# A change to a kernel

A Trainium2 kernel in Tile. Each change is traced through the code before it is run; then its result is given, and at the end why.

## The inputs

From the reference program:

~~~python
kernel_name = 'mk_adj_preln_d4_adj_128_3893f7'
~~~

The reference program's inputs, by name, type and shape:

~~~text
x: float32 [2708, 128]
adj: float32 [2708, 2708]
L1_gnn_msg_w: float32 [128, 256]
L1_gnn_msg_b: float32 [128]
L1_gnn_upd_w: float32 [128, 256]
L1_gnn_upd_b: float32 [128]
L1_gnn_ln_w: float32 [128]
L1_gnn_ln_b: float32 [128]
L2_gnn_W_msg: float32 [128, 128]
L2_gnn_b_msg: float32 [128]
L2_gnn_W_ih: float32 [384, 128]
L2_gnn_W_hh: float32 [384, 128]
L2_gnn_b_ih: float32 [384]
L2_gnn_b_hh: float32 [384]
L3_gnn_ff0_w: float32 [2, 128, 128]
L3_gnn_ff1_w: float32 [2, 128, 128]
L3_gnn_attn_w: float32 [2, 256]
L3_gnn_g1: float32 [128]
L3_gnn_b1: float32 [128]
L3_gnn_g2: float32 [128]
L3_gnn_b2: float32 [128]
~~~

## The kernel

This version passes the check below. Parts that the changes do not touch are left out, as marked.

~~~python
from contextlib import ExitStack
import concourse.bass as bass
import concourse.tile as tile
from concourse import mybir
from concourse._compat import with_exitstack
from concourse.masks import make_identity
F32 = mybir.dt.float32
BF16 = mybir.dt.bfloat16
AF = mybir.ActivationFunctionType
ALU = mybir.AluOpType
AX = mybir.AxisListType
U16 = mybir.dt.uint16
I32 = mybir.dt.int32
U8 = mybir.dt.uint8
PSUM = bass.MemoryType.PSUM
P = 128
N = 2708
D = 128
NT = (N + P - 1) // P
FULL = N // P
TAIL = N - FULL * P
CH = 512
CHUNKS = [(c, min(CH, N - c)) for c in range(0, N, CH)]
HALF = N // 2
EPS = 1e-5
MASKED = -1e30
FMAX = 3.4028234663852886e38
JB = 124
NB = (N + JB - 1) // JB
S = 8
E = P
GROUPS = [(t, min(4, NT - t)) for t in range(0, NT, 4)]
LIMIT = 30.0
def size(t):
    return min(P, N - t * P)
def width(b):
    return min(JB, N - b * JB)
@with_exitstack
def listed_layers(ctx: ExitStack, tc: tile.TileContext, x, adj, w, out, flag):
    nc = tc.nc
    const = ctx.enter_context(tc.tile_pool(name="const", bufs=1))
    small = ctx.enter_context(tc.tile_pool(name="small", bufs=3))
    dram = ctx.enter_context(tc.tile_pool(name="dram", bufs=1, space=bass.MemoryType.DRAM))
    wdram = ctx.enter_context(tc.tile_pool(name="wdram", bufs=2, space=bass.MemoryType.DRAM))
    ps = ctx.enter_context(tc.tile_pool(name="ps", bufs=2, space=PSUM))
    def bank(name):
        return ps.tile([P, CH], F32, tag="ps", name=name)
    xs = const.tile([P, NT, D], F32, name="xs")
    h = const.tile([P, NT, D], F32, name="hs")
    adjT = dram.tile([P, NT, N], F32, name="adjT")
    nc.vector.memset(xs[:, NT - 1, :], 0.0)
    nc.sync.dma_start(xs[:, 0:4, :], x[0 : 4 * P, :].rearrange("(t p) d -> p t d", p=P))
    def load_rest():
        for t, k in GROUPS[1:-1]:
            nc.sync.dma_start(xs[:, t : t + k, :], x[t * P : (t + k) * P, :].rearrange("(t p) d -> p t d", p=P))
        nc.sync.dma_start(xs[:, FULL - 1, :], x[(FULL - 1) * P : FULL * P, :])
        nc.sync.dma_start(xs[0:TAIL, FULL, :], x[FULL * P : N, :])
    ident = const.tile([P, P], F32, name="ident")
    make_identity(nc, ident)
    def load(pool, name, shape=None):
        t = pool.tile(list(shape or w[name].shape), F32, name=name)
        nc.sync.dma_start(t, w[name])
        return t
    def load_columns(pool, name):
        k = w[name].shape[0] // P
        t = pool.tile([P, k], F32, name=name)
        nc.sync.dma_start(t, w[name].rearrange("(k p) -> p k", p=P), allow_slow_non_contiguous=True)
        return t
    def load_rows(pool, name):
        t = pool.tile([P, w[name].shape[0]], F32, name=name)
        nc.sync.dma_start(t, w[name].partition_broadcast(P))
        return t
    minus_half = const.tile([P, NT], F32, name="minus_half")
    nc.vector.memset(minus_half, -0.5)
    def moments(src, name, pool=small):
        k = len(src)
        st = pool.tile([P, k, 6], F32, name=name + "_st")
        mv = pool.tile([P, k, 2], F32, name=name + "_mv")
        r = pool.tile([P, 4, k], F32, name=name + "_r")
        for q in range(k):
            nc.vector.bn_stats(st[:, q, :], src[q])
            nc.vector.bn_aggr(mv[:, q, :], st[:, q, :])
        nc.vector.tensor_scalar(r[:, 3, :], mv[:, :, 1], EPS, None, ALU.add)
        nc.gpsimd.tensor_tensor(r[:, 0, :], r[:, 3, :], minus_half[:, 0:k], ALU.pow)
        return mv, r
    def factors(mv, r):
        rstd, shift, tmp, ve = (r[:, q, :] for q in range(4))
        nc.vector.tensor_tensor(tmp, rstd, rstd, ALU.mult)
        nc.vector.tensor_tensor(tmp, tmp, ve, ALU.mult)
        nc.vector.tensor_scalar(tmp, tmp, -0.5, 1.5, ALU.mult, ALU.add)
        nc.vector.tensor_tensor(rstd, rstd, tmp, ALU.mult)
        nc.vector.scalar_tensor_tensor(shift, mv[:, :, 0], -1.0, rstd, op0=ALU.mult, op1=ALU.mult)
        return rstd, shift
    def scale_rows(dst, src, rstd, shift, func):
        for q in range(len(src)):
            nc.scalar.activation(dst[q], src[q], func, bias=shift[:, q : q + 1], scale=rstd[:, q : q + 1])
    def tiles_of(v, t, k):
        return [v[:, t + q, :] for q in range(k)]
    def normalise(dst, src, t, k, func, name):
        rows = tiles_of(src, t, k)
        scale_rows(tiles_of(dst, t, k), rows, *factors(*moments(rows, name)), func)
    def span(t, k):
        return t * P, min(k * P, N - t * P)
    def turn(dst, p, rows, k, first=0, copy=None):
        for q in range(k):
            m = size(first + q)
            nc.tensor.transpose(p[:, q * P : q * P + m], rows(q)[0:m, :], ident[0:m, 0:m])
        n = span(first, k)[1]
        (copy or nc.vector.tensor_copy)(dst, p[:, 0:n])
    normalise(h, xs, 0, 4, AF.Relu, "n0")
    late = ctx.enter_context(tc.tile_pool(name="late", bufs=1))
    lists = ExitStack()
    keep = lists.enter_context(tc.tile_pool(name="keep", bufs=1))
    val = keep.tile([P, NT, NB, S], F32, name="val")
    col = keep.tile([P, NT, NB, S], U16, name="col")
    own = keep.tile([P, NT], F32, name="own")
    total = keep.tile([P, NT], F32, name="total")
    inv = keep.tile([P, NT], F32, name="inv_deg")
    HB = NB // 2
    HP = 8
    R = 4
    C = 4 * S + R + 1
    count = keep.tile([P, P], F32, name="count")
    nc.gpsimd.iota(count, [[1, P]], base=0, channel_multiplier=0, allow_small_or_imprecise_dtypes=True)
    count_h = keep.tile([P, P], BF16, name="count_h")
    nc.gpsimd.tensor_copy(count_h, count)
    ident_h = keep.tile([P, P], BF16, name="ident_h")
    nc.gpsimd.tensor_copy(ident_h, ident)
    part = keep.tile([P, 1], F32, name="part")
    nc.gpsimd.iota(part, [[0, 1]], base=0, channel_multiplier=1, allow_small_or_imprecise_dtypes=True)
    before = keep.tile([P, P], BF16, name="before")
    nc.gpsimd.tensor_scalar(before, count, part, None, ALU.is_gt)
    ends4 = keep.tile([P, NB, R], BF16, name="ends4")
    rows_n = keep.tile([P, NT, NB], BF16, name="rows_n")
    ends = keep.tile([P, NT, NB], BF16, name="ends")
    some4 = keep.tile([P, 4, NB, S], BF16, name="some4")
    later = keep.tile([P, NB, E], BF16, name="later")
    nc.gpsimd.memset(later, 0.0)
    xb = [keep.tile([P, NB, C], BF16, name=f"xb{q}") for q in range(2)]
    for q in range(2):
        nc.gpsimd.tensor_copy(xb[q][:, :, 4 * S : 4 * S + R], part.unsqueeze(1).to_broadcast([P, NB, R]))
    LATER = NT - 2
    AT_ONCE = 3
# ... lines 144 to 146 left out
    sumT = keep.tile([D, N], F32, name="hT1")
    hT = sumT
    with tc.tile_pool(name="l0c", bufs=1) as fix:
        offdiag = fix.tile([P, P], F32, name="offdiag")
        nc.vector.tensor_scalar(offdiag, ident, -1.0, 1.0, ALU.mult, ALU.add)
        sums = fix.tile([P, NT, len(GROUPS)], F32, name="sums")
        nc.gpsimd.memset(sums, 1.0)
        RT = NT - 4
        flat = fix.tile([P, 4, RT], F32, name="flat")
        shifts, ve, rstd, tmp = (flat[:, q, :] for q in range(4))
        def sum_rows(pool):
            for t in range(4, NT):
                junk = pool.tile([P, D], F32, name="junk")
                nc.scalar.activation(junk, xs[:, t, :], AF.Copy, accum_out=shifts[:, t - 4 : t - 3])
            nc.gpsimd.tensor_scalar(shifts, shifts, -1.0 / D, None, ALU.mult)
        def sum_squares(pool):
            for t in range(4, NT):
                junk = pool.tile([P, D], F32, name="junk")
# ... lines 165 to 174 left out
        def normal_rows(g):
            t, k = GROUPS[g]
            scale_rows(tiles_of(h, t, k), tiles_of(xs, t, k), rstd[:, t - 4 :], shifts[:, t - 4 :], AF.Relu)
        with (
            tc.tile_pool(name="l0", bufs=2) as rows,
            tc.tile_pool(name="l0k", bufs=2) as pool,
            tc.tile_pool(name="l0t", bufs=8) as turned,
            tc.tile_pool(name="l0p", bufs=1, space=PSUM) as acc,
        ):
            accs = [acc.tile([P, CH], F32, name=f"acc{c}") for c in range(len(CHUNKS))]
            sets, marks = {}, {}
            def load_row_tile(n):
                gi, q, m = n // 4, n % 4, size(n)
                if q == 0:
                    sets[gi] = rows.tile([P, 4, N], F32, name="a")
                if m < P:
                    nc.gpsimd.memset(sets[gi][:, q, :], 0.0)
                nc.sync.dma_start(sets[gi][0:m, q, :], adj[n * P : n * P + m, :])
            def list_row_tile(n):
# ... lines 194 to 199 left out
                near = pool.tile([P, 3 * JB], F32, name="near")
# ... lines 201 to 204 left out
                marks[n] = pool.tile([P, P], F32, name="dg")
                nc.gpsimd.tensor_tensor(marks[n][:, 0:m], a[:, d0 : d0 + m], ident[:, 0:m], ALU.mult)
                def block(b):
                    if b0 <= b <= b1:
                        return near[:, b * JB - c0 : b * JB - c0 + width(b)]
                    return a[:, b * JB : b * JB + width(b)]
# ... lines 211 to 219 left out
            def sign_sums(n):
                m = size(n)
                sign = pool.tile([P, N], BF16, name="sign")
                nc.scalar.activation(sign, sets[n // 4][:, n % 4, :], AF.Sign, accum_out=total[:, n : n + 1])
                dg = marks.pop(n)[:, 0:m]
                nc.scalar.activation(dg, dg, AF.Copy, accum_out=own[:, n : n + 1])
            def aggregate_rows(n, ci):
                c, cw = CHUNKS[ci]
                m = size(n)
                nc.tensor.matmul(
                    accs[ci][:, 0:cw], h[0:m, n, :], sets[n // 4][0:m, n % 4, c : c + cw],
                    start=(n == 0), stop=(n == NT - 1),
                )
            def turn_blocks(gi, j):
# ... lines 234 to 242 left out
                aT = turned.tile([P, CH], F32, name="aT")
                nc.scalar.activation(aT[0:k, 0:iw], p[0:k, 0:iw], AF.Copy, accum_out=sums[0:k, j, gi : gi + 1])
                nc.sync.dma_start(adjT[0:k, j, i0 : i0 + iw], aT[0:k, 0:iw])
            with tc.manual_schedule():
# ... lines 247 to 250 left out
                for gi, (g0, gk) in enumerate(GROUPS):
# ... lines 252 to 262 left out
                    for j in range(NT):
# ... lines 264 to 274 left out
                        if gi > 0 and j % 4 == 3 and j < 16 and g0 + 4 + j // 4 < NT:
                            load_row_tile(g0 + 4 + j // 4)
                        if j == NT - 2 and gi + 1 < len(GROUPS):
                            normal_rows(gi + 1)
                nc.vector.tensor_scalar(some4, val[:, 0:4, :, :], 0.0, None, ALU.is_gt)
                with nc.allow_low_precision("counts up to 8"):
                    nc.vector.reduce_sum(rows_n[:, 0:4, :], some4, AX.X)
                for ci, (c, cw) in enumerate(CHUNKS):
                    copy = nc.vector.tensor_copy if ci % 2 == 0 else nc.scalar.copy
                    copy(sumT[:, c : c + cw], accs[ci][:, 0:cw])
        deg = fix.tile([P, 3, NT], F32, name="deg")
        dsum, lim, fin = (deg[:, q, :] for q in range(3))
        nc.vector.reduce_sum(dsum, sums, AX.X)
        nc.vector.reciprocal(inv, dsum)
        nc.vector.tensor_scalar(lim, inv, FMAX, -FMAX, ALU.min, ALU.max)
        nc.vector.tensor_tensor(fin, lim, inv, ALU.is_equal)
        nc.vector.tensor_tensor(inv, lim, fin, ALU.mult)
# ... lines 292 to 296 left out
    gate_b = late.tile([P, 2], F32, name="gate_b")
    half_b = late.tile([P, 1], F32, name="half_b")
    NX = 2 * D + 4
    w_x = late.tile([P, NX], F32, name="w_x")
    def late_weights():
        nc.vector.tensor_tensor(gate_b, b_ih[:, 0:2], b_hh[:, 0:2], ALU.add)
        nc.vector.tensor_scalar(gate_b, gate_b, 0.5, None, ALU.mult)
        nc.vector.tensor_scalar(half_b, b_hh[:, 2:3], 0.5, None, ALU.mult)
        nc.vector.tensor_copy(w_x[:, 0 : 2 * D], ff0T)
        for k in range(2):
            p = bank("p_w")[:, 0:2]
            nc.tensor.matmul(p, ff0[:, k, :], attn[:, 2 * k : 2 * k + 2], start=True, stop=True)
            nc.vector.tensor_copy(w_x[:, 2 * D + k : 2 * D + k + 1], p[:, 1:2])
            nc.vector.tensor_copy(w_x[:, 2 * D + 2 + k : 2 * D + 3 + k], p[:, 0:1])
    with (
        tc.tile_pool(name="l1c", bufs=1) as fix,
        tc.tile_pool(name="l1i", bufs=2) as work,
        tc.tile_pool(name="l1w", bufs=1) as once,
        tc.tile_pool(name="l1s", bufs=4) as selpool,
        tc.tile_pool(name="l1b", bufs=3) as three,
        tc.tile_pool(name="l1q", bufs=2) as putpool,
        tc.tile_pool(name="l1y", bufs=2, space=PSUM) as ypool,
        tc.tile_pool(name="l1m", bufs=2, space=PSUM) as mpool,
        tc.tile_pool(name="l1p", bufs=1, space=PSUM) as acc,
        tc.tile_pool(name="l1r", bufs=1, space=PSUM) as rpool,
    ):
        msg_wT, upd_wT = load(fix, "msg_wT"), load(fix, "upd_wT")
        upd_b, ln_w, ln_b = load_rows(fix, "upd_b"), load_rows(fix, "ln_w"), load_rows(fix, "ln_b")
        msg_b = load_rows(fix, "msg_b")
        src_self = fix.tile([P, 2, D], F32, name="src_self")
        nc.vector.tensor_copy(src_self[:, 0, :], msg_wT[:, 0, :])
        nc.vector.tensor_tensor(src_self[:, 1, :], msg_wT[:, 0, :], msg_wT[:, 1, :], ALU.add)
        d3 = fix.tile([P, NB, 3, D], BF16, name="d3")
        def split(dst, src, rest):
            nc.scalar.copy(dst[0], src)
            nc.vector.tensor_tensor(rest, src, dst[0], ALU.subtract)
            nc.scalar.copy(dst[1], rest)
            nc.gpsimd.tensor_tensor(dst[2], rest, dst[1], ALU.subtract)
        state = {}
        def count_rows(t):
            some = work.tile([P, NB, S], BF16, name="some")
            nc.vector.tensor_scalar(some, val[:, t, :, :], 0.0, None, ALU.is_gt)
            with nc.allow_low_precision("counts up to 8"):
                nc.vector.reduce_sum(rows_n[:, t, :], some, AX.X)
        def compare(dst, numbers, op):
            nc.vector.tensor_tensor(
                dst.rearrange("p b (x r) -> p b x r", r=R),
                count_h.rearrange("p (x r) -> p x r", r=R).unsqueeze(1).to_broadcast([P, NB, P // R, R]),
                numbers.unsqueeze(2).to_broadcast([P, NB, P // R, R]),
                op,
            )
        def load_late(t):
            units = late_blocks[(t - 1) * AT_ONCE : t * AT_ONCE] if t > 0 else []
            if not units:
                return
            cols = work.tile([P, AT_ONCE, JB], F32, name="cols_a")
            state["late", t] = []
            for i, (n, b) in enumerate(units):
                m, k = size(n), width(b)
                nc.sync.dma_start(cols[0:m, i, 0:k], adj[n * P : n * P + m, b * JB : b * JB + k])
                state["late", t].append((n, b, cols[0:m, i, 0:k]))
        def list_late(t):
            units = state.pop(("late", t), [])
            for n, b, a in units:
                nc.vector.max(val[0 : size(n), n, b, :], a)
            for n, b, a in units:
                nc.vector.max_index(col[0 : size(n), n, b, :], val[0 : size(n), n, b, :], a)
        def rank(t):
            p = rpool.tile([P, CH], F32, tag="r", name="p_r")
            nc.tensor.matmul(p[:, 0:NB], before, rows_n[:, t, :], start=True, stop=True)
            nc.vector.tensor_copy(ends[:, t, :], p[:, 0:NB])
            nc.vector.tensor_copy(ends4, p[:, 0:NB].unsqueeze(2).to_broadcast([P, NB, R]))
        def describe(t):
            x = xb[t % 2]
            rest = once.tile([P, NB, S], F32, name="v_r")
            split([x[:, :, q * S : (q + 1) * S] for q in range(3)], val[:, t, :, :], rest)
            nc.gpsimd.tensor_copy(x[:, :, 3 * S : 4 * S], col[:, t, :, :])
            nc.gpsimd.tensor_copy(x[:, :, C - 1], ends[:, t, :])
        def select_rows(t):
            sel = selpool.tile([P, NB, E], BF16, name="sel")
            compare(sel, ends4, ALU.is_ge)
            nc.sync.dma_start(later[0:112, :, :], sel[1:113, :, :])
            nc.sync.dma_start(later[112 : P - 1, :, :], sel[113:P, :, :])
            state[t] = dict(sel=sel, ys=[])
        def finish_rows(t):
            sel = state[t]["sel"]
            nc.vector.tensor_tensor(sel, sel, later, ALU.subtract)
        def fetch(t, half):
            st = state[t]
            if half == 0:
                st["lead"] = work.tile([P, NB, 2 * R], BF16, name="lead")
            y = ypool.tile([P, HB, C], F32, name="y")
            for b in range(HB):
                bb = half * HB + b
                nc.tensor.matmul(y[:, b, :], st["sel"][:, bb, :], xb[t % 2][:, bb, :], start=True, stop=True)
            nc.scalar.copy(
                st["lead"][:, half * HB : (half + 1) * HB, 0 : R + 1], y[:, :, 4 * S : C]
            )
            st["ys"].append(y)
        def place(t):
            st = state[t]
            lead = st["lead"]
            slot = work.tile([P, NB], F32, name="slot")
            nc.vector.tensor_scalar(slot, lead[:, :, R], part, -1.0, ALU.subtract, ALU.mult)
            hot = once.tile([P, NB, S], F32, name="hot")
# ... lines 402 to 407 left out
            picked = once.tile([P, NB, 4, S], F32, name="picked")
            for half, y in enumerate(st.pop("ys")):
                bs = slice(half * HB, (half + 1) * HB)
                nc.vector.tensor_tensor(
                    picked[:, bs, :, :],
                    y[:, :, 0 : 4 * S].rearrange("p b (q s) -> p b q s", s=S),
                    hot[:, bs, :].unsqueeze(2).to_broadcast([P, HB, 4, S]),
                    ALU.mult,
                )
            value = work.tile([P, NB], F32, name="value")
            where = work.tile([P, NB], BF16, name="where")
            with nc.allow_low_precision("column numbers"):
                nc.vector.tensor_reduce(where, picked[:, :, 3, :], AX.X, ALU.max)
            nc.vector.reduce_sum(value, picked[:, :, 0:3, :], AX.XY)
            mine = work.tile([P, NB, P], BF16, name="mine")
            compare(mine, lead[:, :, 0:R], ALU.is_equal)
            st["value"], st["where"], st["mine"] = value, where, mine
        def put_values(t):
            st = state[t]
            for q, n in enumerate((HP, NB - HP)):
                st["put", q] = putpool.tile([P, n, P], F32, name=f"put{q}")
            for b in range(HP):
                nc.gpsimd.tensor_scalar(
                    st["put", 0][:, b, :], st["mine"][:, b, :], st["value"][:, b : b + 1], None, ALU.mult
                )
        def put_more(t, k):
            st = state[t]
            for b in range(HP + (NB - HP) * (k - 1) // (GB - 1), HP + (NB - HP) * k // (GB - 1)):
                nc.scalar.activation(
                    st["put", 1][:, b - HP, :], st["mine"][:, b, :], AF.Identity, scale=st["value"][:, b : b + 1]
                )
        def pass_on(t):
            st = state[t]
            p = rpool.tile([P, 2 * CH], BF16, tag="r", name="p_w")
            nc.tensor.transpose(p[0:NB, 0:E], st.pop("where"), ident_h)
            turned = work.tile([NB, E], BF16, name="where_T")
            nc.scalar.copy(turned, p[0:NB, 0:E])
            passed = wdram.tile([NB, E], BF16, name="passed")
            nc.sync.dma_start(passed, turned)
            st["spread"] = once.tile([P, NB, E], BF16, name="spread")
            nc.sync.dma_start(
                st["spread"].rearrange("p b e -> p (b e)"), passed.rearrange("b e -> (b e)").partition_broadcast(P)
            )
        def columns(t):
            st = state[t]
            st["cols"] = work.tile([P, NB, E], BF16, name="cols")
            nc.vector.tensor_scalar(st["cols"], st.pop("spread"), part, None, ALU.is_equal)
        own_rows, aggs = {}, {}
        def sources(k):
            p = rpool.tile([P, CH], F32, tag="r", name="p_s")
            pv = p.rearrange("p (t c d) -> p t c d", t=2, c=2)
            sb = once.tile([P, 2, 2, D], F32, name="sb")
# ... lines 460 to 469 left out
            if m == P:
                bv = msg_b.unsqueeze(1).unsqueeze(1).to_broadcast([P, 2, 2, D])
                nc.vector.tensor_tensor(sb, pv, bv, ALU.add)
            else:
                for q in range(2):
                    mq = size(2 * k + q)
                    nc.vector.tensor_tensor(sb[0:mq, q, :, :], pv[0:mq, q, :, :], bv[0:mq, :, :], ALU.add)
            s3 = three.tile([P, 3, 2, D], BF16, name="s3")
            rest = once.tile([P, 2, D], F32, name="s_r")
            split([s3[:, q, :, :] for q in range(3)], sb[:, :, 0, :], rest)
            gs = three.tile([P, 2, D], F32, name="gs")
# ... lines 481 to 485 left out
        def combine(t, k):
# ... lines 487 to 490 left out
            p = mpool.tile([P, 4, D], F32, name="p_m")
# ... lines 492 to 502 left out
        def activate(t, k):
            n = min(4, NB - 4 * k)
            g = three.tile([P, 4, D], F32, name="g1")
            nc.scalar.activation(g[:, 0:n, :], state[t].pop(("p", k))[:, 0:n, :], AF.Gelu)
            state[t]["g", k] = g
        def gather(t, k):
            st = state[t]
            m = size(t)
            if k == 0 and t % 4 == 0:
                aggs[t // 4] = acc.tile([P, 4, P], F32, name="agg1")
            agg = aggs[t // 4][:, t % 4, 0:m]
            g = st.pop(("g", k))
            for b in range(4 * k, min(4 * k + 4, NB)):
                put = (st["put", 0][:, b, 0:m] if b < HP else st["put", 1][:, b - HP, 0:m])
                nc.tensor.matmul(agg, g[:, b - 4 * k, :], put, start=(b == 0), stop=False)
        def close_tile(t):
# ... lines 519 to 524 left out
            if t == first + k - 1:
                p = aggs[g]
                aggs[g] = once.tile([D, 4, P], F32, name="aggT")
# ... lines 528 to 532 left out
        STEPS = 8
        ups = {}
        def update(g, step):
            t, k = GROUPS[g]
            if step == 0:
                u = work.tile([P, 4, D], F32, name="u1")
                p = rpool.tile([P, CH], F32, tag="r", name="p_u")
# ... lines 540 to 573 left out
        def updates(t):
            for g, (first, k) in enumerate(GROUPS):
                step = t - (first + k + 1)
                if 0 <= step < STEPS:
                    update(g, step)
        GB = (NB + 3) // 4
# ... lines 580 to 625 left out
        def spread_sums(g):
            t, k = GROUPS[g]
            p = mpool.tile([P, 4, D], F32, name="p_m")
            for q in range(k):
                m = size(t + q)
                nc.tensor.transpose(p[0:m, q, :], sumT[:, (t + q) * P : (t + q) * P + m], ident)
            state["p", g] = p
        def enter(g):
            t, k = GROUPS[g]
            p = state.pop(("p", g))
            for q in range(k):
                m = size(t + q)
                nc.vector.scalar_tensor_tensor(
                    xs[0:m, t + q, :], p[0:m, q, :], inv[0:m, t + q : t + q + 1], xs[0:m, t + q, :],
                    op0=ALU.mult, op1=ALU.add,
                )
            state["m", g] = moments(tiles_of(xs, t, k), "n1")
        def rows(g):
            t, k = GROUPS[g]
            scale_rows(tiles_of(h, t, k), tiles_of(xs, t, k), *factors(*state.pop(("m", g))), AF.Relu)
        def turn_rows(g):
            t, k = GROUPS[g]
            c, n = span(t, k)
            turn(hT[:, c : c + n], bank("p_h1"), lambda q: h[:, t + q, :], k, t, nc.scalar.copy)
        def blocks_of(g):
            return 4 * g, min(4, NB - 4 * g)
# ... lines 652 to 666 left out
        def split_destinations(g):
            rest = once.tile([P, 4, D], F32, tag="sb", name="d_r")
            for src, dst, q0, q1, k in state.pop(("d", g)):
                r = rest[0:k, q0:q1, :]
                nc.vector.tensor_tensor(r, src, dst[0], ALU.subtract)
                nc.scalar.copy(dst[1], r)
                nc.gpsimd.tensor_tensor(dst[2], r, dst[1], ALU.subtract)
        def fetch_both(t):
            for half in range(2):
                fetch(t, half)
        def put_rest(t):
            for k in range(1, GB):
                put_more(t, k)
# ... lines 680 to 693 left out
            def fourth():
                split_destinations(4)
                destinations(5)
            def fifth():
                split_destinations(5)
                put_values(1)
# ... lines 700 to 704 left out
        lost = fix.tile([P, 3, NT], F32, name="lost1")
        nc.vector.reduce_sum(lost[:, 0, :], rows_n, AX.X)
        nc.vector.tensor_scalar(lost[:, 1, :], own, 0.0, None, ALU.is_gt)
        nc.vector.tensor_scalar(lost[:, 2, :], own, 0.0, None, ALU.is_lt)
        nc.vector.tensor_tensor(lost[:, 0, :], lost[:, 0, :], lost[:, 1, :], ALU.add)
        nc.vector.tensor_tensor(lost[:, 0, :], lost[:, 0, :], lost[:, 2, :], ALU.subtract)
        nc.vector.tensor_tensor(lost[:, 0, :], lost[:, 0, :], total, ALU.not_equal)
        nc.vector.reduce_sum(flag, lost[:, 0, :], AX.X)
        over = fix.tile([P, 2], F32, name="over1")
        many = once.tile([P, NT, NB], BF16, tag="picked", name="many")
        nc.vector.tensor_tensor(many, ends, rows_n, ALU.add)
        nc.vector.tensor_scalar(many, many, float(E), None, ALU.is_gt)
        nc.vector.reduce_sum(over[:, 0:1], many, AX.XY)
        nc.vector.tensor_scalar(many, val[:, :, :, S - 1], 0.0, None, ALU.is_gt)
        nc.vector.reduce_sum(over[:, 1:2], many, AX.XY)
        for q in range(2):
            nc.vector.tensor_tensor(flag, flag, over[:, q : q + 1], ALU.add)
    lists.close()
    l3 = ctx.enter_context(tc.tile_pool(name="l3", bufs=1))
    h3 = l3.tile([P, NT, D], F32, name="h3")
    mask = l3.tile([P, NT, N], U8, name="mask")
    hv = l3.tile([P, NT, 2, D + 1], F32, name="hv")
    lift = l3.tile([P, NT, 2], F32, name="lift")
    row = l3.tile([P, 2, N], F32, name="row")
    score = l3.tile([P, NT, 4], F32, name="score")
    nc.gpsimd.memset(score[:, NT - 1, :], 0.0)
    ident_8 = l3.tile([P, P], U8, name="ident_8")
    nc.vector.tensor_copy(ident_8, ident)
    PIECE = 5
    RUNS = ((0, 3), (3, 8), (11, 8), (19, 3))
    MOST = 8
    accs = ctx.enter_context(tc.tile_pool(name="l23p", bufs=1, space=PSUM))
    clock = [0.0]
    following = []
    def follow(steps):
        following.append([steps, clock[0]])
    def spend(units):
        clock[0] += units
    def advance():
        for f in list(following):
            while f[1] <= clock[0]:
                wait = next(f[0], None)
                if wait is None:
                    following.remove(f)
                    break
                f[1] = clock[0] + wait
    ready = set()
    def weigh(run, unit, pool):
        c, n = span(*run)
        j, k = divmod(unit, 2)
        kj = size(j)
        wt = pool.tile([P, n], F32, name="wt")
        nc.vector.scalar_tensor_tensor(
            wt[0:kj, :], row[0:kj, k, c : c + n], lift[0:kj, j, k : k + 1], mask[0:kj, j, c : c + n],
            op0=ALU.max, op1=ALU.mult,
        )
        return wt
    def products(run, numbers, pool, ahead, before=None):
        banks = None
        wts = []
        units = 2 * NT
        touched = set()
        for u in range(units + ahead):
            if u < units:
                while u // 2 not in ready:
                    spend(0.5)
                    advance()
                wts.append(weigh(run, u, pool))
            v = u - ahead
            if v < 0:
                continue
            if v == 0:
                if before:
                    before()
                banks = banks_of(run, numbers)
            r0, rn = run
            j, k = divmod(v, 2)
            kj = size(j)
            wt = wts[v]
            for q in range(rn):
                m = size(r0 + q)
                s = k * rn + q
                nc.tensor.matmul(
                    banks[s // 3][0:m, s % 3, :], wt[0:kj, q * P : q * P + m], hv[0:kj, j, k, :],
# ... lines 789 to 792 left out
            advance()
        return banks
    def banks_of(run, numbers):
        return [
            accs.tile([P, CH], F32, tag=f"acc{b}", name="att")[:, 0 : 3 * (D + 1)].rearrange("p (s d) -> p s d", s=3)
            for b in numbers[0 : (2 * run[1] + 2) // 3]
        ]
    def in_place(run, banks):
        r0, rn = run
        sums = [banks[s // 3][:, s % 3, :] for s in range(2 * rn)]
        inv3 = out_pool.tile([P, 2 * MOST], F32, name="inv3")
        for k in range(2):
            for q0, q1 in ((0, rn - 1), (rn - 1, rn)):
                m, s = size(r0 + q1 - 1), k * rn
                if q1 > q0:
                    nc.vector.reciprocal(
                        inv3[0:m, s + q0 : s + q1], banks[s // 3][0:m, (s + q0) % 3 : (s + q1 - 1) % 3 + 1, D]
                    )
        return sums, inv3, False
    def evacuate(run, banks):
        r0, rn = run
        res = out_pool.tile([P, 2 * MOST, D + 1], F32, name="res")
        inv3 = out_pool.tile([P, 2 * MOST], F32, name="inv3")
        tails = (rn - 1, 2 * rn - 1) if size(r0 + rn - 1) < P else ()
        for s in tails:
            nc.gpsimd.memset(res[:, s, :], 1.0)
        s = 0
        while s < 2 * rn:
            k = min(3 - s % 3, 2 * rn - s)
            m = P
            if s in tails:
                k, m = 1, TAIL
            elif s + k - 1 in tails:
                k -= 1
            copy = nc.vector.tensor_copy if s // 3 % 3 == 2 else nc.scalar.copy
            copy(res[0:m, s : s + k, :], banks[s // 3][0:m, s % 3 : s % 3 + k, :])
            s += k
        nc.vector.reciprocal(inv3[:, 0 : 2 * rn], res[:, 0 : 2 * rn, D])
        return [res[:, s, :] for s in range(2 * rn)], inv3, True
    def close(run, sums, first):
        res, inv3, whole = sums
        k0 = min(2, run[1] - first)
        t0 = run[0] + first
        n = 2 * k0
        att = out_pool.tile([P, 4, D], F32, name="att_s")
        for s in range(n):
            i = s % 2 * run[1] + first + s // 2
            m = P if whole else size(t0 + s // 2)
            if m < P:
                nc.gpsimd.memset(att[:, s, :], 0.0)
            nc.vector.scalar_tensor_tensor(
                att[0:m, s, :], res[i][0:m, 0:D], inv3[0:m, i : i + 1], h3[0:m, t0 + s // 2, :],
                op0=ALU.mult, op1=ALU.add,
            )
# ... lines 847 to 855 left out
        zT = out_pool.tile([P, 4, P], F32, name="z4T")
# ... lines 857 to 867 left out
        el = out_pool.tile([P, 2, 2, D], F32, name="el")[:, 0:k0, :, :]
        po = out_pool.tile([P, 2, 2, D], F32, name="po")[:, 0:k0, :, :]
# ... lines 870 to 872 left out
        less = out_pool.tile([P, 2, D], F32, name="less")
# ... lines 874 to 877 left out
        y = out_pool.tile([P, 2, D], F32, name="y")
# ... lines 879 to 882 left out
        for q in range(k0):
            m, i = size(t0 + q), (t0 + q) * P
            nc.sync.dma_start(out[i : i + m, :], y[0:m, q, :])
    def close_run(run, sums, apart=9):
        for first in range(0, run[1], 2):
            follow(close(run, sums, first))
            yield apart
    with (
        tc.tile_pool(name="l2a", bufs=3) as apool,
        tc.tile_pool(name="l2g", bufs=1) as pool,
        tc.tile_pool(name="l2z", bufs=2) as zpool,
        tc.tile_pool(name="l3v", bufs=4) as vpool,
        tc.manual_schedule(),
    ):
        def aggregate(t0, k0, pa, j0):
            c, n = span(t0, k0)
            jn = min(PIECE, NT - j0)
            a = apool.tile([P, PIECE, CH], F32, name="a2")
# ... lines 901 to 918 left out
        def finish_chunk(t0, k0, pa):
            c, n = span(t0, k0)
            u = n / CH
            aggc = pool.tile([D, CH], F32, tag="t2", name="aggc")
            nc.scalar.copy(aggc[:, 0:n], pa[:, 0:n])
            hc = zpool.tile([D, CH], F32, name="hc")
# ... lines 925 to 933 left out
            msg = pool.tile([D, CH], F32, name="msg")
            nc.scalar.activation(msg[:, 0:n], p[:, 0:n], AF.Relu, bias=b_msg[:, 0:1])
            prz = [accs.tile([P, CH], F32, tag=f"acc{2 + k}", name="p_rz") for k in range(2)]
            ph = accs.tile([P, CH], F32, tag="acc4", name="p_hn")
            pi = accs.tile([P, CH], F32, tag="acc5", name="p_in")
            nc.tensor.matmul(ph[:, 0:n], W_hhT[:, 2 * D : 3 * D], hc[:, 0:n], start=True, stop=True)
            half_n = pool.tile([D, CH], F32, tag="t1", name="half_n")
# ... lines 941 to 943 left out
            gate = pool.tile([D, 2, CH], F32, name="gate")
# ... lines 945 to 949 left out
            nn = pool.tile([D, CH], F32, tag="t2", name="nn")
# ... lines 951 to 956 left out
            y = pool.tile([D, CH], F32, tag="t1", name="y2")
# ... lines 958 to 979 left out
            z = zpool.tile([P, 4, D], F32, name="z3")
            scale_rows(tiles_of(z, 0, k0), h_rows, *factors(*mv), AF.Identity)
            yield 4
            zT = zpool.tile([D, CH], F32, name="z3T")
# ... lines 984 to 989 left out
            for q in range(k0):
# ... lines 991 to 994 left out
                spend(0.6)
                nc.scalar.activation(hv[0:m, t, :, D], p[0:m, 2 * D : 2 * D + 2], AF.Exp, scale=0.01)
                nc.scalar.activation(lift[0:m, t, :], p[0:m, 2 * D : 2 * D + 2], AF.Exp, scale=0.99)
                nc.scalar.copy(score[0:m, t, :], p[0:m, 2 * D : NX])
                for k in range(2):
                    nc.vector.tensor_scalar(
                        hv[0:m, t, k, 0:D], p[0:m, k * D : (k + 1) * D], hv[0:m, t, k, D : D + 1], None, ALU.mult
                    )
                ready.add(t)
                yield 1
            own_e = zpool.tile([P, 8], F32, name="own_e")
# ... lines 1006 to 1012 left out
            turned = zpool.tile([8, P], F32, name="own_T")
            nc.scalar.copy(turned[0 : 2 * k0, :], p[0 : 2 * k0, 0:P])
            passed = wdram.tile([8, P], F32, name="own_d")
            nc.scalar.dma_start(passed[0 : 2 * k0, :], turned[0 : 2 * k0, :])
            yield 6
            for k in range(2):
                nc.scalar.dma_start(
                    row[:, k, c : c + n],
                    passed[k * k0 : (k + 1) * k0, :].rearrange("t i -> (t i)")[0:n].partition_broadcast(P),
                )
        for g, (t0, k0) in enumerate(GROUPS):
            pa = accs.tile([P, CH], F32, tag=f"acc{g % 2}", name="p_agg")
# ... lines 1025 to 1029 left out
            advance()
        last = RUNS[0]
        banks = products(last, (0, 1), vpool, 2)
    out_pool = ctx.enter_context(tc.tile_pool(name="l3o", bufs=2))
    wide = out_pool.tile([P, 2, NT * 4], F32, name="wide")
# ... lines 1035 to 1037 left out
    over = out_pool.tile([P, 1], F32, name="over3")
    nc.vector.reduce_sum(over, wide, AX.XY)
    nc.vector.tensor_tensor(flag, flag, over, ALU.add)
    with tc.tile_pool(name="l3w", bufs=5) as wpool, tc.manual_schedule():
        for run, numbers in zip(RUNS[1:], ((2, 3, 4, 5, 0, 1), (2, 3, 4, 5, 0, 1), (2, 3))):
            def work_off(last=last, banks=banks):
                follow(close_run(last, evacuate(last, banks)))
            banks = products(run, numbers, wpool, 3, work_off)
            last = run
        follow(close_run(last, in_place(last, banks), 2))
        while following:
            spend(1)
            advance()
@with_exitstack
def dense_layers(ctx: ExitStack, tc: tile.TileContext, x, adj, w, out):
    nc = tc.nc
    const = ctx.enter_context(tc.tile_pool(name="const", bufs=1))
    small = ctx.enter_context(tc.tile_pool(name="small", bufs=4))
    ps = ctx.enter_context(tc.tile_pool(name="ps", bufs=2, space=PSUM))
    def bank(name):
        return ps.tile([P, CH], F32, tag="ps", name=name)
    xs = const.tile([P, NT, D], F32, name="xs")
    hs = const.tile([P, NT, D + 1], F32, name="hs")
# ... lines 1061 to 1065 left out
    ident = const.tile([P, P], F32, name="ident")
    make_identity(nc, ident)
    offdiag = const.tile([P, P], F32, name="offdiag")
    nc.vector.tensor_scalar(offdiag, ident, -1.0, 1.0, ALU.mult, ALU.add)
    ones = const.tile([P, P], BF16, name="ones")
    nc.vector.memset(ones, 1.0)
    def load_matrix(name):
        t = const.tile(list(w[name].shape), F32, name=name)
        nc.scalar.dma_start(t, w[name])
        return t
    def load_columns(name):
        k = w[name].shape[0] // P
        t = const.tile([P, k], F32, name=name)
        nc.scalar.dma_start(t, w[name].rearrange("(k p) -> p k", p=P), allow_slow_non_contiguous=True)
        return t
    def load_rows(name):
        t = const.tile([P, w[name].shape[0]], F32, name=name)
        nc.scalar.dma_start(t, w[name].partition_broadcast(P))
        return t
# ... lines 1085 to 1092 left out
    def over_groups(v, groups):
        return v.unsqueeze(1).to_broadcast([P, groups, D])
    def layer_norm(dst, src, groups, relu=False, gain=None, shift=None):
        with tc.tile_pool(name="ln", bufs=1) as pool:
            xc = pool.tile([P, groups, D], F32, name="ln_xc")
            sq = pool.tile([P, groups, D], F32, name="ln_sq")
            st = pool.tile([P, 4, groups], F32, name="ln_st")
            mean, var, rstd, tmp = (st[:, k, :] for k in range(4))
            nc.vector.reduce_sum(mean, src, AX.X)
            nc.vector.tensor_scalar(mean, mean, -1.0 / D, None, ALU.mult)
            nc.vector.tensor_tensor(xc, src, mean.unsqueeze(2).to_broadcast([P, groups, D]), ALU.add)
# ... lines 1104 to 1121 left out
    def rows_to_T(dst, rows):
        for t0 in range(0, NT, 4):
            p = bank("p_rT")
            ts_ = range(t0, min(t0 + 4, NT))
            for k, t in enumerate(ts_):
                nc.tensor.transpose(p[:, k * P : k * P + size(t)], rows[0 : size(t), t, :], ident[0 : size(t), 0 : size(t)])
            c = min(4 * P, N - t0 * P)
            nc.vector.tensor_copy(dst[:, t0 * P : t0 * P + c], p[:, 0:c])
    def block_T(dst, src, n, evacuate):
        for t0 in range(0, NT, 4):
            p = bank("p_bT")
            ts_ = list(range(t0, min(t0 + 4, NT)))
            for k, t in enumerate(ts_):
                nc.tensor.transpose(p[0 : size(t), k * P : k * P + n], src[0:n, t * P : t * P + size(t)], ident[0:n, 0:n])
            pv = p.rearrange("p (k n) -> p k n", n=P)
            whole = sum(size(t) == P for t in ts_)
            evacuate(dst[:, t0 : t0 + whole, 0:n], pv[:, 0:whole, 0:n])
            if whole < len(ts_):
                evacuate(dst[0:TAIL, FULL, 0:n], pv[0:TAIL, whole, 0:n])
    layer_norm(h, xs, NT, relu=True)
    with tc.tile_pool(name="l0", bufs=3) as pool, tc.tile_pool(name="l0p", bufs=6, space=PSUM) as acc:
        G = 3
        for e0 in range(0, NT, G):
            es = list(range(e0, min(e0 + G, NT)))
            c0, cw = e0 * P, min(G * P, N - e0 * P)
            a = pool.tile([P, NT, G * P], F32, name="a0")
# ... lines 1148 to 1153 left out
            accs = [acc.tile([P, D + 1], F32, tag="acc", name="acc0") for _ in es]
# ... lines 1155 to 1163 left out
            for k, e in enumerate(es):
                m = size(e)
                deg = small.tile([P, 3], F32, name="deg")
# ... lines 1167 to 1174 left out
    layer_norm(h, xs, NT, relu=True)
    with tc.tile_pool(name="l1", bufs=1) as keep:
        hT = keep.tile([D, N], F32, name="hT1")
        sT = keep.tile([D, N], F32, name="sT")
        dT = keep.tile([D, N], F32, name="dT")
        agg = keep.tile([D, 2, N], F32, name="agg1")
# ... lines 1181 to 1188 left out
        with (
            tc.tile_pool(name="l1a", bufs=1) as apool,
            tc.tile_pool(name="l1s", bufs=2) as spool,
            tc.tile_pool(name="l1r", bufs=3) as rpool,
            tc.tile_pool(name="l1g", bufs=3) as gpool,
            tc.tile_pool(name="l1p", bufs=2, space=PSUM) as bpool,
        ):
            for t in range(NT):
                m = size(t)
                a = apool.tile([P, N], F32, name="a1")
                nc.sync.dma_start(a[0:m, :], adj[t * P : t * P + m, :])
                parts = spool.tile([P, 3, N], BF16, name="parts")
# ... lines 1201 to 1204 left out
                for r0 in range(0, m, 4):
                    rows = rpool.tile([P, N], BF16, name="rows")
                    for q in range(4):
                        nc.sync.dma_start(rows[32 * q : 32 * q + 3, :], parts[r0 + q : r0 + q + 1, :, :])
                    for q in range(4):
                        i = t * P + r0 + q
                        g = gpool.tile([P, N], F32, name="g")
                        nc.scalar.activation(g, dT, AF.Gelu, bias=sT[:, i : i + 1])
                        for s in range(2):
                            b = bpool.tile([P, 3 * CH], F32, name="b")
# ... lines 1215 to 1229 left out
        u = keep.tile([P, NT, D], F32, name="u1")
# ... lines 1231 to 1239 left out
        layer_norm(u, u, NT, gain=ln_w, shift=ln_b)
        nc.vector.tensor_tensor(xs, xs, u, ALU.add)
    layer_norm(h, xs, NT, relu=True)
    with tc.tile_pool(name="l2", bufs=1) as keep:
        hT = keep.tile([D, N], F32, name="hT2")
        aggT = keep.tile([D, N], F32, name="agg2")
        rows_to_T(hT, h)
        bias = keep.tile([P, 2], F32, name="bias2")
        nc.vector.tensor_tensor(bias, b_ih[:, 0:2], b_hh[:, 0:2], ALU.add)
        with (
            tc.tile_pool(name="l2a", bufs=3) as apool,
            tc.tile_pool(name="l2t", bufs=2) as tpool,
            tc.tile_pool(name="l2p", bufs=2, space=PSUM) as acc,
        ):
            for t in range(NT):
                m = size(t)
                a = apool.tile([P, N], F32, name="a2")
                nc.sync.dma_start(a[0:m, :], adj[t * P : t * P + m, :])
                aT = tpool.tile([P, NT, P], F32, name="aT2")
                block_T(aT, a, m, nc.vector.tensor_copy if t % 2 else nc.scalar.copy)
                p = acc.tile([P, P], F32, name="p_agg")
# ... lines 1261 to 1264 left out
        with tc.tile_pool(name="l2g", bufs=2) as pool, tc.tile_pool(name="l2q", bufs=1, space=PSUM) as gates:
            for c, n in CHUNKS:
# ... lines 1267 to 1269 left out
                msg = pool.tile([P, CH], F32, name="msg")
                nc.scalar.activation(msg[:, 0:n], p[:, 0:n], AF.Relu, bias=b_msg[:, 0:1])
                rz = []
                for k in range(2):
                    p = gates.tile([P, CH], F32, name=f"p_rz{k}")
                    nc.tensor.matmul(p[:, 0:n], W_ihT[:, k * D : (k + 1) * D], msg[:, 0:n], start=True, stop=False)
                    nc.tensor.matmul(p[:, 0:n], W_hhT[:, k * D : (k + 1) * D], hc, start=False, stop=True)
                    gate = pool.tile([P, CH], F32, name=f"gate{k}")
# ... lines 1278 to 1280 left out
                pi = gates.tile([P, CH], F32, name="p_in")
                nc.tensor.matmul(pi[:, 0:n], W_ihT[:, 2 * D : 3 * D], msg[:, 0:n], start=True, stop=True)
                ph = gates.tile([P, CH], F32, name="p_hn")
                nc.tensor.matmul(ph[:, 0:n], W_hhT[:, 2 * D : 3 * D], hc, start=True, stop=True)
                nn = pool.tile([P, CH], F32, name="nn")
# ... lines 1286 to 1290 left out
                y = pool.tile([P, CH], F32, name="y2")
# ... lines 1292 to 1300 left out
    layer_norm(h, xs, NT, relu=True)
    with tc.tile_pool(name="l3", bufs=1) as keep:
        hh = keep.tile([P, NT, 2, D], F32, name="hh")
        dst = keep.tile([P, 2, N], F32, name="dst")
        src = keep.tile([P, 2, NT], F32, name="src")
        att = keep.tile([P, NT, 2, D], F32, name="att")
        nc.vector.memset(att[:, NT - 1, :, :], 0.0)
        with tc.tile_pool(name="l3n", bufs=1) as pre:
            xn = pre.tile([P, NT, D], F32, name="xn")
            xnT = pre.tile([D, N], F32, name="xnT")
# ... lines 1311 to 1317 left out
            for k in range(2):
                hhT = pre.tile([D, N], F32, name="hhT")
# ... lines 1320 to 1325 left out
                spread = pre.tile([P, P], F32, name="spread")
# ... lines 1327 to 1338 left out
        with (
            tc.tile_pool(name="l3a", bufs=2) as apool,
            tc.tile_pool(name="l3e", bufs=3) as epool,
            tc.tile_pool(name="l3t", bufs=2) as tpool,
            tc.tile_pool(name="l3p", bufs=2, space=PSUM) as acc,
        ):
            for t in range(NT):
                m = size(t)
                a = apool.tile([P, N], F32, name="a3")
# ... lines 1348 to 1351 left out
                for k in range(2):
                    e = epool.tile([P, N], F32, name="e")
                    ev = e[0:m, :]
                    st = small.tile([P, 5], F32, name="st3")
# ... lines 1356 to 1366 left out
                    eT = tpool.tile([P, NT, P], F32, name="eT")
                    block_T(eT, e, m, nc.scalar.copy)
                    p = acc.tile([P, D], F32, name="p_att")
# ... lines 1370 to 1379 left out
        with tc.tile_pool(name="l3o", bufs=3) as pool:
            for t in range(NT):
# ... lines 1382 to 1385 left out
                aT = pool.tile([P, 2 * P], F32, name="aT3")
# ... lines 1387 to 1395 left out
                el = pool.tile([P, 2 * D], F32, name="el")
                po = pool.tile([P, 2 * D], F32, name="po")
# ... lines 1398 to 1406 left out
def kernel(**inputs):
# ... lines 1408 to 1410 left out
    def halves_T(a):
        return np.asarray(a).reshape(D, 2, D).transpose(2, 1, 0)
    def heads_T(a):
        a = np.asarray(a)
        return a.transpose(2, 0, 1).reshape(a.shape[2], -1)
# ... lines 1416 to 1441 left out
    for name, a in laid_out.items():
        a = np.ascontiguousarray(a)
        arrays[f"in_{name}"] = a
        aps[name] = nc.dram_tensor(f"in_{name}", a.shape, mybir.dt.from_np(a.dtype), kind="ExternalInput").ap()
    out = nc.dram_tensor("out", (N, D), F32, kind="ExternalOutput").ap()
    with tile.TileContext(nc) as tc:
        with tc.tile_pool(name="flag", bufs=1) as pool:
            lost = pool.tile([P, 1], F32, name="lost_rows")
            listed_layers(tc, aps["x"], aps["adj"], aps, out, lost)
            count = pool.tile([1, 1], I32, name="count")
            with tc.tile_pool(name="flagp", bufs=1, space=PSUM) as one:
                ones = pool.tile([P, 1], F32, name="ones1")
                nc.vector.memset(ones, 1.0)
                p = one.tile([1, 1], F32, name="p_flag")
# ... lines 1456 to 1463 left out
~~~

## The check

Each version is built for the chip and then run in the instruction-level simulator with its race detector on. The run must end, and the outputs must be finite and agree with the reference within bounds. A version can fail by a data race, a semaphore race, a deadlock, NaN or inf, wrong values, a read of memory that it has not written, or a refusal by the build. The simulator fills memory that was never written with NaN and refuses most reads of bytes that still belong to an earlier tile. Tile gives a tile its slot at its first write; tiles of one tag take their slots in the order in which the code first writes them, while other ready work may be reordered; a deadlock over slots is found when the kernel is built.

## Change 1, to the kernel above

~~~diff
--- before.py
+++ after.py
@@ -333,6 +333,9 @@
             nc.scalar.copy(dst[1], rest)
             nc.gpsimd.tensor_tensor(dst[2], rest, dst[1], ALU.subtract)
         state = {}
+        wheres = [fix.tile([P, P], BF16, name=f"where{q}") for q in range(2)]
+        for q in range(2):
+            nc.gpsimd.memset(wheres[q], 0.0)
         def count_rows(t):
             some = work.tile([P, NB, S], BF16, name="some")
             nc.vector.tensor_scalar(some, val[:, t, :, :], 0.0, None, ALU.is_gt)
@@ -415,9 +418,9 @@
                     ALU.mult,
                 )
             value = work.tile([P, NB], F32, name="value")
-            where = work.tile([P, NB], BF16, name="where")
+            where = wheres[t % 2]
             with nc.allow_low_precision("column numbers"):
-                nc.vector.tensor_reduce(where, picked[:, :, 3, :], AX.X, ALU.max)
+                nc.vector.tensor_reduce(where[:, 0:NB], picked[:, :, 3, :], AX.X, ALU.max)
             nc.vector.reduce_sum(value, picked[:, :, 0:3, :], AX.XY)
             mine = work.tile([P, NB, P], BF16, name="mine")
             compare(mine, lead[:, :, 0:R], ALU.is_equal)
@@ -439,7 +442,7 @@
         def pass_on(t):
             st = state[t]
             p = rpool.tile([P, 2 * CH], BF16, tag="r", name="p_w")
-            nc.tensor.transpose(p[0:NB, 0:E], st.pop("where"), ident_h)
+            nc.tensor.transpose(p[:, 0:E], st.pop("where"), ident_h)
             turned = work.tile([NB, E], BF16, name="where_T")
             nc.scalar.copy(turned, p[0:NB, 0:E])
             passed = wdram.tile([NB, E], BF16, name="passed")
@@ -728,6 +731,9 @@
     row = l3.tile([P, 2, N], F32, name="row")
     score = l3.tile([P, NT, 4], F32, name="score")
     nc.gpsimd.memset(score[:, NT - 1, :], 0.0)
+    nc.gpsimd.memset(hv[:, NT - 1, :, :], 0.0)
+    nc.gpsimd.memset(lift[:, NT - 1, :], 0.0)
+    nc.gpsimd.memset(mask[:, NT - 1, :], 0)
     ident_8 = l3.tile([P, P], U8, name="ident_8")
     nc.vector.tensor_copy(ident_8, ident)
     PIECE = 5
@@ -752,10 +758,9 @@
     def weigh(run, unit, pool):
         c, n = span(*run)
         j, k = divmod(unit, 2)
-        kj = size(j)
-        wt = pool.tile([P, n], F32, name="wt")
+        wt = pool.tile([P, run[1] * P], F32, name="wt")
         nc.vector.scalar_tensor_tensor(
-            wt[0:kj, :], row[0:kj, k, c : c + n], lift[0:kj, j, k : k + 1], mask[0:kj, j, c : c + n],
+            wt[:, 0:n], row[:, k, c : c + n], lift[:, j, k : k + 1], mask[:, j, c : c + n],
             op0=ALU.max, op1=ALU.mult,
         )
         return wt
@@ -779,13 +784,11 @@
                 banks = banks_of(run, numbers)
             r0, rn = run
             j, k = divmod(v, 2)
-            kj = size(j)
             wt = wts[v]
             for q in range(rn):
-                m = size(r0 + q)
                 s = k * rn + q
                 nc.tensor.matmul(
-                    banks[s // 3][0:m, s % 3, :], wt[0:kj, q * P : q * P + m], hv[0:kj, j, k, :],
+                    banks[s // 3][:, s % 3, :], wt[:, q * P : (q + 1) * P], hv[:, j, k, :],
                     start=(v < 2 and s // 3 not in touched), stop=(j == NT - 1), skip_group_check=True,
                 )
                 touched.add(s // 3)
~~~

### Trace

1. The diff, hunk by hunk.
 - Hunk 1: two persistent BF16 [128,128] tiles, `where0` and `where1`, in `fix`, cleared by gpsimd memsets.
 - Hunk 2: `place` takes `wheres[t % 2]` and reduces into columns 0:NB, instead of a fresh `work` tile [P, NB].
 - Hunk 3: `pass_on` transposes the whole [128,128] tile into `p[:, 0:E]`, rpool tag "r", BF16.
 - Hunk 4: gpsimd memsets of the last row tile (index 21) of `hv`, `lift` and `mask` in `l3`.
 - Hunk 5: `weigh` allocates `wt` as [P, run[1]*P], not [P, n], and computes on all 128 partitions, still over columns 0:n.
 - Hunk 6: `products` multiplies with all 128 partitions of `wt` and `hv`, takes 128 columns of `wt` for every q, and writes all 128 rows of the PSUM slice.

2. Constants. N = 2708, so NT = 22, FULL = 21, TAIL = 2708 - 2688 = 20. JB = 124 gives NB = 22. E = 128. D+1 = 129. RUNS = (0,3), (3,8), (11,8), (19,3), covering tiles 0 to 21.

3. Hunks 1 to 3: does the transpose read unwritten columns? The memset covers all 128 columns of both tiles, and `nc.vector.tensor_reduce(where[:, 0:NB], picked[:, :, 3, :], ...)` rewrites only 0:22. Columns 22:128 stay 0.0, so the whole stationary tile is defined. The identity `ident_h` is [128,128] BF16, matching the contraction over 128 partitions. The output is [128,128] BF16 inside a [P, 2*CH] BF16 tile, 2048 bytes or one bank. The Trainium skill's PSUM page says transposes write the input dtype uncast, in two-byte pairs; 128 elements is an even count at a 4-byte start, so each lands at its own address. Only `p[0:NB, 0:E]` is read afterwards. Every byte here is defined.

4. Does reusing two fixed tiles race? At t = 0 `where0` is written and later transposed; at t = 2 it is written again. The transpose of t = 0 is a tracked reader of that tile, so the write at t = 2 gets a wait on it. Could the code trace `place(t+2)` before `pass_on(t)`, losing data? The `period` lines that order these calls are left out. The old form had `work` with bufs=2 and one tile per t, so `place(t+2)` traced before `pass_on(t)` would have had its write wait for the slot that `pass_on(t)` frees, and could have ended in a slot deadlock. With that form building without a slot deadlock, the traced order likely already has `pass_on(t)` before `place(t+2)`. Likely no value is lost.

5. The `fix` growth is 2 x 256 = 512 bytes per partition, with two 64-byte slots removed from `work`. The total cannot be formed from the printed lines, and the growth is small.

6. Hunk 4: legality and order. `hv`, `lift` and `mask` are SBUF tiles, so gpsimd may write them. They are [P,22,2,129] F32, [P,22,2] F32 and [P,22,2708] U8; index 21 exists in each. The memsets are issued outside the manual schedule and precede the later writes in code. For j = 21 the later writes `hv[0:m, t, :, D]`, `lift[0:m, t, :]` and the `hv[0:m, t, k, 0:D]` scaling use m = 20, so partitions 20:128 keep zero. The overlap is a tracked write after write. The lines of `aggregate` that write `mask` are partly left out; rows 20:128 of tile 21 are at least zeroed first.

7. Hunk 5 on partitions, for j = 21. `row[:, k, c : c + n]` comes from `partition_broadcast(P)`, so all 128 partitions hold it. `row` holds finite values, `lift` is 0 on 20:128 and `mask` is 0, so max(row, 0) * 0 is 0 there. `hv` is 0 on those partitions too, so the matmul adds 0. The contraction dimension is sound. For the other j all 128 partitions are real rows, as before.

8. Hunk 5 on columns. Is `wt` filled as far as the matmul reads?
 - Run (0,3): `span` gives c = 0, n = min(384, 2708) = 384. The tile is 384 wide, all written. q = 0,1,2 read 0:128, 128:256, 256:384. Defined.
 - Run (3,8): c = 384, n = min(1024, 2324) = 1024. Tile 1024 wide, all written.
 - Run (11,8): c = 1408, n = min(1024, 1300) = 1024. All written.
 - Run (19,3): c = 2432, n = min(384, 276) = 276. The tile is 384 wide, but `wt[:, 0:n]` writes only 0:276.

9. In run (19,3) the matmul operand for q = 2 is `wt[:, q * P : (q + 1) * P]`, columns 256:384. Columns 276:384 are 108 floats per partition, bytes 1104 to 1536. Does any other line write them? `weigh` is the only writer of `wt`, and there is no memset of it. `hv`, `lift` and `mask` were padded, but these padded partitions are sources, while the missing columns belong to destinations. The old code sliced `q * P + m` with m = size(21) = 20, that is 256:276, exactly up to n. The new slice drops that bound.

10. What do those bytes hold? `wpool` has bufs=5 and tag `wt` shared by runs (3,8), (11,8) and (19,3), with a slot of 4096 bytes. Before the last run each slot has held 1024-column tiles many times: 44 units per run over 5 slots. So bytes 1104 to 1536 were last written under an earlier `wt` tile, and the first tile of the last run claims the slot without rewriting them. The simulator refuses most reads of bytes that still belong to an earlier tile. This occurs at u = 0 of run (19,3), when v = 0 (ahead = 3, so after the fourth `weigh`), q = 2, on any schedule.

11. Does the output side add anything? `banks[s // 3][:, s % 3, :]` is 129 floats at offset 0, 129 or 258, up to 387 of 512, in one bank. Rows 20:128 of the tail slices would receive the stale products, but `in_place` reads `size(...)` rows for its last piece and `close` uses m = 20 there. The results would not be consumed, yet the read of the operand itself remains. First-matmul flags (`v < 2 and s // 3 not in touched`) are unchanged, and covering all four quadrants does not break the accumulation.

12. Weighing. The `where` widening and the zero padding of tile 21 are backed by memsets. The unbounded column slice of `wt` in run (19,3) is certain, with 108 columns unwritten in a recycled slot, and no earlier fault was found. The forecast is a refused read of memory still holding another tile's data, in the last `products` call.

Verdict before the run: it reads memory that it has not written, or goes out of bounds (chance of passing: 4 in 100).

### Result

The version read memory that it had not written, or went out of bounds.

~~~text
RuntimeError: Attempt to read data for sbuf tensor wt_11941 (id: 1203) accessed memory that's potentially conflicting with
  - wt_11867 (line 761, id: 1198)
~~~

## Trying a fix

Steps 8 to 10 found this fault. The reader `wt_11941` (id 1203) and the earlier holder `wt_11867` (id 1198, allocated at line 761) lie five ids apart, matching `wpool`'s five buffers. The repair must write columns 276:384, keeping the full-width matmuls.

~~~diff
--- before.py
+++ after.py
@@ -760,4 +760,6 @@
         j, k = divmod(unit, 2)
         wt = pool.tile([P, run[1] * P], F32, name="wt")
+        if n < run[1] * P:
+            nc.vector.memset(wt[:, n : run[1] * P], 0.0)
         nc.vector.scalar_tensor_tensor(
             wt[:, 0:n], row[:, k, c : c + n], lift[:, j, k : k + 1], mask[:, j, c : c + n],
~~~

The memset fills the 108 missing columns in all 44 `wt` tiles of run (19,3); the other runs have no gap. Its range is disjoint from `wt[:, 0:n]`, and both writes are on VectorE ahead of the matmul, so no new pair of engines and no extra space arise. Rows 20:128 of the tail sums become zero and are not consumed by `in_place` or `close`. A numerical or ordering fault in left-out lines after the stopped matmul remains the small risk. Chance of passing: 91 in 100.

The patched version passed the check.

The pass confirms that columns 276:384 of the short run's `wt` tiles were what the check refused, and that no second fault lay behind them in the simulator; the patched version was not run on a chip. The memset cures the fault by defining each byte read. It keeps the full-width matmuls and adds 44 VectorE instructions. The try's statement that `close` does not consume rows 20:128 was read from its printed lines; parts of `close` are left out. No other printed place shows the slip. The change's other hunks were not tested alone.

## Why change 1 failed

The rule is the checker's, given with the check and by the message: most reads, this matmul's among them, may not touch bytes that still belong to an earlier tile. Taking a slot does not define its bytes; only a write to them does. Before the change the slice ended at `q * P + m`, with m = 20 for tile 21, and so stopped where the written columns stop.

On a chip (not run), each `wt` column feeds one output row. Stale columns reach only rows 20:128 of tile 21, and the printed lines of `in_place` and `close` and the store stop at m = 20. Only the checker objects.

The trace in hindsight. Step 9 decided it, with step 8's n = 276 and step 10's recycled slots. Step 10 has one false detail: "This occurs at u = 0". With ahead = 3, v = u - ahead reaches 0 at u = 3, which its own "after the fourth `weigh`" implies. Step 4 names `period` lines that are not printed; its order of `pass_on(t)` before `place(t+2)` is inferred from the old form's two `work` buffers, since the lines that order these calls are left out. The patched version keeps the `wheres` tiles and the memsets of `hv`, `lift` and `mask`, so the simulator accepts those; this settles nothing about a chip. Step 11 correctly saw that the stale products go unconsumed in the printed lines.

To carry over. When a change replaces a tail-bounded slice by a full 128-column one, compare the columns written in the last, short run with those the matmul reads, even if the extra output rows are discarded. Zero-padding the source partitions does not fill the destination columns.
